# A change to a kernel

A Trainium2 kernel in raw Bass. Each change is traced through the code before it is run; then its result is given, and at the end why.

## The inputs

The reference program's inputs, by name, type and shape:

~~~text
L0_attn_x: float32 [8, 512, 128]
L0_attn_ln0_g: float32 [128]
L0_attn_ln0_b: float32 [128]
L0_attn_ln1_g: float32 [128]
L0_attn_ln1_b: float32 [128]
L0_attn_time_decay: float32 [128]
L0_attn_time_first: float32 [128]
L0_attn_tm_k: float32 [128]
L0_attn_tm_v: float32 [128]
L0_attn_tm_r: float32 [128]
L0_attn_Wk: float32 [128, 128]
L0_attn_Wv: float32 [128, 128]
L0_attn_Wr: float32 [128, 128]
L0_attn_Wo: float32 [128, 128]
L0_attn_cm_k: float32 [128]
L0_attn_cm_r: float32 [128]
L0_attn_Wck: float32 [128, 512]
L0_attn_Wcv: float32 [512, 128]
L0_attn_Wcr: float32 [128, 128]
L0_ffn_ln1_g: float32 [128]
L0_ffn_ln1_b: float32 [128]
L0_ffn_ln2_g: float32 [128]
L0_ffn_ln2_b: float32 [128]
L0_ffn_Wq: float32 [128, 128]
L0_ffn_Wk: float32 [128, 128]
L0_ffn_Wv: float32 [128, 128]
L0_ffn_Wo: float32 [128, 128]
L0_ffn_Wg: float32 [128, 8]
L0_ffn_W1: float32 [8, 128, 512]
L0_ffn_b1: float32 [8, 512]
L0_ffn_W2: float32 [8, 512, 128]
L0_ffn_b2: float32 [8, 128]
~~~

## The kernel

This version passes the check below. Parts that the changes do not touch are left out, as marked.

~~~python
from contextlib import ExitStack
import concourse.bass as bass
from concourse import mybir
F32 = mybir.dt.float32
F32R = mybir.dt.float32r
U32 = mybir.dt.uint32
ALU = mybir.AluOpType
ACT = mybir.ActivationFunctionType
AX_X = mybir.AxisListType.X
P = 128
EPS = 1e-5
VEC = ["L0_attn_ln0_g", "L0_attn_ln0_b", "L0_attn_ln1_g", "L0_attn_ln1_b", "L0_attn_time_decay",
       "L0_attn_time_first", "L0_attn_tm_k", "L0_attn_tm_v", "L0_attn_tm_r", "L0_attn_cm_k",
       "L0_attn_cm_r", "L0_ffn_ln1_g", "L0_ffn_ln1_b", "L0_ffn_ln2_g", "L0_ffn_ln2_b"]
SQUARE = ["L0_attn_Wk", "L0_attn_Wv", "L0_attn_Wr", "L0_attn_Wo", "L0_attn_Wcr",
          "L0_ffn_Wq", "L0_ffn_Wk", "L0_ffn_Wv", "L0_ffn_Wo"]
class Signal:
    def __init__(self, handle, per, start):
        self.sem, self.per, self.start = handle, per, start
    def at(self, b, k):
        return b * self.per + (k + self.start)
    def due(self, b, k):
        return not isinstance(b, int) or self.at(b, k) > self.start
class Chain:
    def __init__(self, engine, handle, per):
        self.engine, self.sem, self.per = engine, handle, per
    def begin(self, b, k=0):
        self.b, self.k = b, k
    def step(self, instruction):
        self.k += 1
        instruction.then_inc(self.sem, 1)
    def wait(self):
        self.engine.wait_ge(self.sem, self.b * self.per + self.k)
    def link(self, instruction):
        self.step(instruction)
        self.wait()
    def end(self):
        assert self.k == self.per, (self.sem, self.k, self.per)
def build(nc, t, out):
    x = t["L0_attn_x"]
    B, T, C = x.shape
    NT = T // P
    F = t["L0_attn_Wck"].shape[1]
    NF = F // P
    E = t["L0_ffn_Wg"].shape[1]
    H, DH = 16, C // 16
    G = 4
    NG = H // G
    HW = P // G
    RS = 3 * DH
    RM = RS + 2
    SCALE = float(DH) ** -0.5
    NEG = -1e38
    assert C == P and T == 512 and E == 8 and NF == 4
    with ExitStack() as ctx:
        def sb(name, shape, dt=F32):
            return ctx.enter_context(nc.sbuf_tensor(name, shape, dt))
        def bank(name, shape):
            return ctx.enter_context(nc.psum_tensor(name, shape, F32))
        def sig(name, per=1, start=0):
            return Signal(ctx.enter_context(nc.semaphore(name)), per, start)
        def sem(name):
            return ctx.enter_context(nc.semaphore(name))
# ... lines 64 to 71 left out
        NV = len(VEC)
# ... lines 73 to 84 left out
        X = sb("X", [P, NT, C])
        Z0 = sb("Z0", [P, NT, C])
        ZA = sb("ZA", [P, NT, C])
        XA = sb("XA", [P, T + 1])
        D = sb("D", [P, T])
        MK = sb("MK", [P, T])
        MV = sb("MV", [P, T])
        MR = sb("MR", [P, T])
        K = sb("K", [P, T])
        V = sb("V", [P, T])
        R = sb("R", [P, T])
        PP = sb("PP", [P, T + 1])
        EE = sb("EE", [P, 4, T])
        EV = sb("EV", [P, T])
        AA = sb("AA", [P, T + 1])
        BB = sb("BB", [P, T + 1])
        N2 = K
        D1 = D
        DD = EV
        N1 = EV
        GT = MV
        Y1 = sb("Y1", [P, NT, C])
        KK = EE
        RT = Z0
        X1 = sb("X1", [P, NT, C])
        Z1 = sb("Z1", [P, NT, C])
        HT = sb("HT", [P, T])
        QA = sb("QA", [P, NT, H, HW])
        KA = sb("KA", [P, NT, H, HW])
        VA = sb("VA", [P, NT, H, HW])
        KT = sb("KT", [P, NG, T], F32R)
# ... lines 116 to 122 left out
        NM = sb("NM", [P, NT, H])
        Q2 = sb("Q2", [P, 2, T], F32R)
        PT = sb("PT", [P, 2 * G, T])
        CT = sb("CT", [P, T])
        RD = sb("RD", [P, NT, G])
        CX = sb("CX", [P, NT, H, DH])
        Z1b = sb("Z1b", [P, NT, C])
        CXT = sb("CXT", [P, T])
        Y3 = sb("Y3", [P, NT, C])
        XZ = sb("XZ", [P, NT, C])
        RES = sb("RES", [P, NT, C])
        ZM = sb("ZM", [P, NT, C])
        MT = sb("MT", [P, T])
        MH = sb("MH", [P, T], F32R)
        ML = sb("ML", [P, T], F32R)
# ... lines 138 to 142 left out
        EX = sb("EX", [P, NT, E])
        PR = sb("PR", [P, NT, E])
        M8 = sb("M8", [P, NT, 8])
        I8 = sb("I8", [P, NT, 8], U32)
        IF = sb("IF", [P, NT, 2])
# ... lines 148 to 151 left out
        WT = sb("WT", [P, NT, E])
        WTT = CXT[0:E, :]
# ... lines 154 to 170 left out
        USES = ["kt2", "qt2", "kt3", "qt3", "q2_1", "wo", "xc", "kk0", "kk1", "q2_2", "kk2", "kk3", "rr", "kv", "zh", "k",
                "kt0", "q2_3", "q", "ZA", "qt0", "K", "V", "R", "kt1", "qt1", "q2_0", "v"]
        def turns_late(u):
            return -1 if u.isupper() else int(u in ("q2_1", "q2_2", "q2_3", "kt2", "qt2", "kt3", "qt3"))
        def use(b, name):
            late, at = turns_late(name), USES.index(name)
            if not isinstance(b, int):
                before = use(3, name) - 3 * len(USES)
                return b * len(USES) + before
            own = b + late
            return sum(0 <= n - turns_late(u) < B and (n < own or i < at)
                       for n in range(-1, own + 1) for i, u in enumerate(USES))
# ... lines 183 to 202 left out
        g_ready = sig("g_ready")
        kk_ready = sig("kk_ready", NF)
        y1x_ready = sig("y1x_ready")
        rt_ready = sig("rt_ready")
# ... lines 207 to 209 left out
        NS = NG * NT * G
# ... lines 211 to 213 left out
        t_taken = sig("t_taken", NS)
        m_ready = sig("m_ready", NG)
        v_full = sig("v_full", NG * NT)
        c_full = sig("c_full", NG)
        ct_ready = sig("ct_ready", NG)
        cx_ready = sig("cx_ready", NG)
        kept = sig("kept")
        X_CTX, X_OUT, X_ROWS, X_LOGITS, X_GATE, X_BIAS = range(6)
        x_full = sig("x_full", 6)
        x_taken = sig("x_taken", 6)
        h_full = sig("h_full", E * NF)
        h_taken = sig("h_taken", E * NF, start=1)
        y_full = sig("y_full", E, start=1)
        y_taken = sig("y_taken", E, start=1)
        SCORES = (0, 4, 4, 4, 4, 0, 0, 0)
        def score_tiles(k):
            return range(sum(SCORES[:k]), sum(SCORES[:k + 1]))
        def expert_chunk(s):
            return divmod((s - 6) % SLOTS, NT)
        c_stats = sig("c_stats")
        c_rstd = sig("c_rstd")
        zm_ready = sig("zm_ready")
        ml_ready = sig("ml_ready")
        ex_ready = sig("ex_ready")
        wt_ready = sig("wt_ready")
        out_done = sig("out_done", 16, start=16)
        dve_h, dve_a, dve_c = sem("dve_h"), sem("dve_a"), sem("dve_c")
        dve_m, dve_x = sem("dve_m"), sem("dve_x")
        pool_h, pool_a, pool_c = sem("pool_h"), sem("pool_a"), sem("pool_c")
        def chunk(ap, c):
            return ap[:, c * P:(c + 1) * P]
        def heads(ap):
            return ap.rearrange("p (c h d) -> p c h d", h=H, d=DH)
        def tokens(ap):
            return ap.rearrange("p (c n) -> p c n", c=NT)
        def apart(engine):
            i = int(engine is nc.gpsimd)
            idle_turn[i] = (idle_turn[i] + 1) % 16
            unread = idle[:, i, idle_turn[i]:idle_turn[i] + 1]
            if engine is nc.gpsimd:
                engine.tensor_tensor(unread, half[:, 0:1], half[:, 0:1], ALU.mult)
            else:
                engine.tensor_copy(unread, half[:, 0:1])
        SLOTS, PER = 8 * NG, 8
        FIRST, FIRST_HEAD = 6, 20
        def roles(tail, head, core, post, first=FIRST):
            for s in range(first, SLOTS):
                yield s, tail, head, core, post, None
            for s in range(FIRST):
                yield s, head, None, tail, core, post
        def over(engine, turn):
            turn(None, 0, None, None, FIRST_HEAD)
            turn(0, 1, None, None)
            turn(1, 2, 0, None)
            with engine.Fori(2, B - 1) as n:
                turn(n, n + 1, n - 1, n - 2)
            turn(B - 1, None, B - 2, B - 3)
            turn(None, None, B - 1, B - 2)
            turn(None, None, None, B - 1)
        def extras(s, *parts):
            for b, table in parts:
                if b is not None:
                    for step in table.get(s, ()):
                        step(b)
# ... lines 278 to 284 left out
            def load(b):
                if x_used.due(b, 0):
                    sp.wait_ge(x_used.sem, x_used.at(b, 0))
                sp.dma_start(X[:, :, :], x[b].rearrange("(c p) n -> p c n", p=P)).then_inc(x_in.sem, 16)
            def store(b):
                sp.wait_ge(y_taken.sem, y_taken.at(b, E))
                sp.dma_start(out[b].rearrange("(c p) n -> p c n", p=P), RES[:, :, :]).then_inc(out_done.sem, 16)
# ... lines 292 to 310 left out
        N_VEC, N_SQ, N_CONST = 16 * (NV + 1), 16 * (len(SQUARE) + 4), 10 + E
        @block.gpsimd
        def _(pool):
# ... lines 314 to 347 left out
            def shift(b, u):
                pool.wait_ge(a_taken, use(b, u) + 1)
                return pool.tensor_tensor(D[:, :], XA[:, 1:T + 1], XA[:, 0:T], ALU.subtract)
            def head_norm(b):
                own_h.begin(b)
                pool.wait_ge(h_stats.sem, h_stats.at(b, 1))
                apart(pool)
                rstd(own_h, mvH, rsH, True).then_inc(h_rstd.sem, 1)
                own_h.end()
            def head_shift(b):
                shift(b, "ZA").then_inc(hd_ready.sem, 1)
            def head_sigmoid(b):
                pool.wait_ge(a_taken, use(b, "R") + 1)
                apart(pool)
                pool.tensor_scalar(R[:, :], R[:, :], 0.5, 0.5, ALU.mult, ALU.add).then_inc(r_ready.sem, 1)
            def side(b):
                pool.wait_ge(exps_ready.sem, exps_ready.at(b, 1))
                pool.tensor_tensor(N2[:, :], EE[:, 3, :], V[:, :], ALU.mult).then_inc(n2_ready.sem, 1)
            def wkv_out(b):
                own_a.begin(b)
                pool.wait_ge(bb_ready.sem, bb_ready.at(b, 1))
                own_a.link(pool.tensor_tensor(D1[:, :], EE[:, 2, :], BB[:, 0:T], ALU.mult))
                pool.tensor_tensor(D1[:, :], D1[:, :], EE[:, 3, :], ALU.add).then_inc(d1_ready.sem, 1)
            def residual(b):
                pool.wait_ge(za_ready.sem, za_ready.at(b, 1))
                pool.tensor_tensor(Y1[:, :, :], Y1[:, :, :], X[:, :, :], ALU.add).then_inc(y1x_ready.sem, 1)
            def sigmoid(b):
                pool.wait_ge(a_taken, use(b, "rr") + 1)
                apart(pool)
                pool.tensor_scalar(RT[:, :, :], RT[:, :, :], 0.5, 0.5, ALU.mult, ALU.add).then_inc(rt_ready.sem, 1)
            def norm_1(b):
                own_a.begin(b, 1)
                pool.wait_ge(a_stats.sem, a_stats.at(b, 1))
                apart(pool)
                rstd(own_a, mvA, rsA, False).then_inc(a_rstd.sem, 1)
            def tail_shift(b):
                shift(b, "xc").then_inc(d_ready.sem, 1)
            def square(b):
                for f in range(NF):
                    pool.wait_ge(a_taken, use(b, f"kk{f}") + 1)
                    pool.tensor_tensor(KK[:, f, :], KK[:, f, :], KK[:, f, :], ALU.mult).then_inc(kk_ready.sem, 1)
            def norm_2(b):
                own_a.begin(b, 2)
                pool.wait_ge(a_stats.sem, a_stats.at(b, 2))
                apart(pool)
                rstd(own_a, mvA, rsA, True).then_inc(a_rstd.sem, 1)
                own_a.end()
            def residual_2(b):
                pool.wait_ge(a_rstd.sem, a_rstd.at(b, 2))
                apart(pool)
                for c in range(NT):
                    last = pool.tensor_scalar(Z1[:, c, :], X1[:, c, :], mvA[:, c, 0:1], rsA[:, 0, c:c + 1],
                                              ALU.subtract, ALU.mult)
                last.then_inc(z1_ready.sem, 1)
            def keep(b):
                pool.wait_ge(z1_ready.sem, z1_ready.at(b, 1))
                if y_taken.due(b - 1, 1):
                    pool.wait_ge(y_taken.sem, y_taken.at(b - 1, 1))
                pool.tensor_tensor(XZ[:, :, :], X1[:, :, :], Z1[:, :, :], ALU.add)
                pool.tensor_scalar(Z1b[:, :, :], Z1[:, :, :], 1.0, None, ALU.mult).then_inc(kept.sem, 1)
            def c_norm(b):
                own_c.begin(b)
                pool.wait_ge(c_stats.sem, c_stats.at(b, 1))
                apart(pool)
                rstd(own_c, mvC, rsC, False).then_inc(c_rstd.sem, 1)
                own_c.end()
            def c_split(b):
                pool.wait_ge(x_taken.sem, x_taken.at(b, X_ROWS + 1))
                pool.tensor_tensor(ML[:, :], MT[:, :], MH[:, :].bitcast(F32), ALU.subtract).then_inc(ml_ready.sem, 1)
            HEAD = {21: (head_norm,), 24.5: (head_shift,), 27.5: (head_sigmoid,)}
            TAIL = {1: (side,), 3.5: (wkv_out,), 9: (norm_1,), 10.5: (tail_shift,), 11.5: (residual,), 13: (square,), 15.5: (sigmoid,), 17: (norm_2,),
                    18: (residual_2,)}
            CORE = {12: (keep,)}
            POST = {0: (c_norm,), 3: (c_split,)}
            def turn(*elements):
                for s, tail, head, core, post, past in roles(*elements):
                    for at in (s, s + 0.5):
                        extras(at, (post, POST), (core, CORE), (tail, TAIL), (head, HEAD))
            over(pool, turn)
        @block.scalar
        def _(act):
            act.wait_ge(s_colT, 1)
            act.activation(cols[:, :], psA[:, 0:NV + E * NF], ACT.Copy).then_inc(s_cols, 1)
            act.wait_ge(s_cols, 1)
            act.activation(wdec[:, :], col["L0_attn_time_decay"], ACT.Exp).then_inc(s_dec, 1)
            act.wait_ge(s_const, N_CONST)
            act.activation(idle_act[:, :], half[:, 0:1], ACT.Copy).then_inc(h_taken.sem, 1)
            def affine(dst, src, g, c):
                return act.activation(dst, src, ACT.Identity, bias=col[c], scale=col[g])
            def head_rows(b):
                act.wait_ge(a_full, use(b, "ZA") + 1)
                affine(XA[:, 1:T + 1], psA[:, :], "L0_attn_ln0_g", "L0_attn_ln0_b").then_inc(a_taken, 1)
            def head_k(b):
                act.wait_ge(a_full, use(b, "K") + 1)
                act.activation(K[:, :], psA[:, :], ACT.Copy).then_inc(a_taken, 1)
            def head_v(b):
                act.wait_ge(a_full, use(b, "V") + 1)
                act.activation(V[:, :], psA[:, :], ACT.Copy).then_inc(a_taken, 1)
            def head_r(b):
                act.wait_ge(a_full, use(b, "R") + 1)
                act.activation(R[:, :], psA[:, :], ACT.Tanh, scale=0.5).then_inc(a_taken, 1)
            def wkv_exps(b):
                act.wait_ge(args_ready.sem, args_ready.at(b, 1))
                act.activation(EE[:, :, :], EE[:, :, :], ACT.Exp).then_inc(exps_ready.sem, 1)
            def rows_1(b):
                act.wait_ge(a_full, use(b, "xc") + 1)
                affine(XA[:, 1:T + 1], psA[:, :], "L0_attn_ln1_g", "L0_attn_ln1_b").then_inc(a_taken, 1)
            def relu(f):
                def step(b):
                    act.wait_ge(a_full, use(b, f"kk{f}") + 1)
                    act.activation(KK[:, f, :], psA[:, :], ACT.Relu).then_inc(a_taken, 1)
                return step
            def receptance(b):
                act.wait_ge(a_full, use(b, "rr") + 1)
                act.activation(RT[:, :, :], tokens(psA[:, :]), ACT.Tanh, scale=0.5).then_inc(a_taken, 1)
            def rows_2(b):
                act.wait_ge(a_full, use(b, "zh") + 1)
                affine(HT[:, :], psA[:, :], "L0_ffn_ln1_g", "L0_ffn_ln1_b").then_inc(a_taken, 1)
            def split_k(b):
                act.wait_ge(a_full, use(b, "k") + 1)
                act.activation(KA[:, :, :, 0:DH].bitcast(F32R), heads(psA[:, :]), ACT.Copy).then_inc(hi_ready.sem, 1)
                act.wait_ge(hi_ready.sem, hi_ready.at(b, 1))
                act.activation(KA[:, :, :, 2 * DH:RS], KA[:, :, :, 0:DH], ACT.Copy).then_inc(hi_copied.sem, 1)
            def split_q(b):
                act.wait_ge(a_full, use(b, "q") + 1)
                act.activation(QA[:, :, :, 0:DH].bitcast(F32R), heads(psA[:, :]), ACT.Copy).then_inc(hi_ready.sem, 1)
                act.wait_ge(hi_ready.sem, hi_ready.at(b, 2))
                act.activation(QA[:, :, :, DH:2 * DH], QA[:, :, :, 0:DH], ACT.Copy).then_inc(hi_copied.sem, 1)
            def take_kt(g):
                def step(b):
                    act.wait_ge(a_full, use(b, f"kt{g}") + 1)
                    act.activation(KT[:, g, :], psA[:, :], ACT.Copy).then_inc(a_taken, 1)
                return step
            def take_qt(g):
                def step(b):
                    act.wait_ge(a_full, use(b, f"qt{g}") + 1)
                    act.activation(Q1[:, g, :], psA[:, :], ACT.Copy).then_inc(a_taken, 1)
                return step
            def take_v(b):
                if v_full.due(b, 0):
                    act.wait_ge(v_full.sem, v_full.at(b, 0))
                act.wait_ge(a_full, use(b, "v") + 1)
                act.activation(VA[:, :, :, 0:DH], heads(psA[:, :]), ACT.Copy).then_inc(a_taken, 1)
            def q2(b, g):
                act.wait_ge(a_full, use(b, f"q2_{g}") + 1)
                act.activation(Q2[:, g % 2, :], psA[:, :], ACT.Copy).then_inc(a_taken, 1)
            def exps(b, g, c, j):
                n = g * NT * G + c * G + j
                if j == 0 and v_full.due(b, g * NT + c - 1):
                    act.wait_ge(v_full.sem, v_full.at(b, g * NT + c - 1))
                act.wait_ge(t_full.sem, t_full.at(b, n + 1))
                act.activation(PT[:, (c % 2) * G + j, :], psT[:, n % 2, :], ACT.Exp,
                               scale=SCALE).then_inc(t_taken.sem, 1)
            def c_ctx(b):
                act.wait_ge(x_full.sem, x_full.at(b, X_CTX + 1))
                act.activation(CXT[:, :], psX[:, :], ACT.Copy).then_inc(x_taken.sem, 1)
            def c_norm(b):
                act.wait_ge(x_full.sem, x_full.at(b, X_ROWS + 1))
                affine(MH[:, :], psX[:, :], "L0_ffn_ln2_g", "L0_ffn_ln2_b")
                affine(MT[:, :], psX[:, :], "L0_ffn_ln2_g", "L0_ffn_ln2_b").then_inc(x_taken.sem, 1)
            def c_gate(b):
                act.wait_ge(x_taken.sem, x_taken.at(b, X_LOGITS + 1))
                act.activation(EX[:, :, :], EX[:, :, :], ACT.Exp).then_inc(ex_ready.sem, 1)
            def c_gate_t(b):
                act.wait_ge(x_full.sem, x_full.at(b, X_GATE + 1))
                act.activation(WTT, psX[0:E, :], ACT.Copy).then_inc(x_taken.sem, 1)
            def gelu(b, e, f):
                if f == 0 and y_full.due(b, e - 1):
                    act.wait_ge(y_full.sem, y_full.at(b, e - 1))
                act.wait_ge(h_full.sem, h_full.at(b, e * NF + f + 1))
                act.activation(H1[:, e % 2, f, :], psT[:, f % 2, :], ACT.Gelu_apprx_tanh,
                               bias=cols[:, NV + e * NF + f:NV + e * NF + f + 1]).then_inc(h_taken.sem, 1)
            HEAD = {23.5: (head_rows,), 26: (head_k,), 26.5: (head_v,), 27: (head_r,)}
            TAIL = {0: (wkv_exps,), 10: (rows_1,), 12: (relu(0),), 12.5: (relu(1),), 14: (relu(2),), 14.5: (relu(3),), 15: (receptance,),
                    19: (rows_2,), 20: (split_k,), 21: (take_kt(0),), 22: (split_q,), 24.5: (take_qt(0),), 28: (take_kt(1),), 28.5: (take_qt(1),), 30.5: (take_v,)}
            CORE = {0.5: (take_kt(2),), 1: (take_qt(2),), 2: (take_kt(3),), 3: (take_qt(3),)}
            POST = {2: (c_norm,), 4: (c_gate,), 13: (c_gate_t,)}
            def turn(*elements):
                for s, tail, head, core, post, past in roles(*elements):
                    g, k = divmod(s, PER)
                    for i in range(2):
                        extras(s + i / 2, (post, POST), (core, CORE), (head, HEAD), (tail, TAIL))
                        if k < NT and core is not None:
                            exps(core, g, k, 2 * i)
                            exps(core, g, k, 2 * i + 1)
                        if k >= NT and post is not None:
                            gelu(post, 2 * g + (k - NT) // 2, (k - NT) % 2 * 2 + i)
                        if k == 5 and i == 0:
                            nxt = core if g + 1 < NG else tail
                            if nxt is not None:
                                q2(nxt, (g + 1) % NG)
                    if s == SLOTS - 1 and core is not None:
                        c_ctx(core)
            over(act, turn)
        @block.tensor
        def _(pe):
            pe.wait_ge(s_ident, 2)
            pe.wait_ge(s_vec, N_VEC)
            pe.transpose(psA[:, 0:NV + E * NF], rows[:, :], ident[0:NV + E * NF, 0:NV + E * NF]).then_inc(s_colT, 1)
            pe.wait_ge(s_cols, 1)
            pe.wait_ge(s_const, N_CONST)
            pe.wait_ge(s_sq, N_SQ)
            def transposes(dst, src):
                for c in range(NT):
                    last = pe.transpose(chunk(dst, c), src[:, c, :], ident[:, :])
                return last
            def to_tokens(dst, src, w):
                for c in range(NT):
                    last = pe.matmul(chunk(dst, c), chunk(src, c), w, start=True, stop=True)
                return last
            def head_rows(b):
                pe.wait_ge(zh_ready.sem, zh_ready.at(b, 1))
                if not isinstance(b, int) or b > 0:
                    pe.wait_ge(a_taken, use(b, "ZA"))
                transposes(psA, ZA).then_inc(a_full, 1)
            def head_k(b):
                pe.wait_ge(hmix_ready.sem, hmix_ready.at(b, 1))
                pe.wait_ge(a_taken, use(b, "K"))
                pe.matmul(psA[:, :], sq["L0_attn_Wk"][:, :], MK[:, :], start=True, stop=True).then_inc(a_full, 1)
            def head_v(b):
                pe.wait_ge(hmix_ready.sem, hmix_ready.at(b, 2))
                pe.wait_ge(a_taken, use(b, "V"))
                pe.matmul(psA[:, :], sq["L0_attn_Wv"][:, :], MV[:, :], start=True, stop=True).then_inc(a_full, 1)
            def head_r(b):
                pe.wait_ge(hmix_ready.sem, hmix_ready.at(b, 3))
                pe.wait_ge(a_taken, use(b, "R"))
                pe.matmul(psA[:, :], sq["L0_attn_Wr"][:, :], MR[:, :], start=True, stop=True).then_inc(a_full, 1)
            def time_mix_out(b):
                pe.wait_ge(g_ready.sem, g_ready.at(b, 1))
                pe.wait_ge(a_taken, use(b, "wo"))
                to_tokens(psA, GT, sq["L0_attn_Wo"][:, :]).then_inc(a_full, 1)
            def rows_1(b):
                pe.wait_ge(za_ready.sem, za_ready.at(b, 1))
                pe.wait_ge(a_taken, use(b, "xc"))
                transposes(psA, ZA).then_inc(a_full, 1)
            def channel_mix_in(f):
                def step(b):
                    if f == 0:
                        pe.wait_ge(mix_ready.sem, mix_ready.at(b, 1))
                    pe.wait_ge(a_taken, use(b, f"kk{f}"))
                    pe.matmul(psA[:, :], chunk(wck, f), MK[:, :], start=True, stop=True).then_inc(a_full, 1)
                return step
            def receptance(b):
                pe.wait_ge(mix_ready.sem, mix_ready.at(b, 2))
                pe.wait_ge(a_taken, use(b, "rr"))
                to_tokens(psA, MR, sq["L0_attn_Wcr"][:, :]).then_inc(a_full, 1)
            def channel_mix_out():
                for c in range(NT):
                    for f in range(NF):
                        last = pe.matmul(chunk(psA, c), chunk(KK[:, f, :], c), wcv[:, f, :],
                                         start=(f == 0), stop=(f == NF - 1))
                return last
            def channel_mix(b):
                pe.wait_ge(kk_ready.sem, kk_ready.at(b, NF))
                pe.wait_ge(a_taken, use(b, "kv"))
                channel_mix_out().then_inc(a_full, 1)
            def rows_2(b):
                pe.wait_ge(za_ready.sem, za_ready.at(b, 2))
                pe.wait_ge(a_taken, use(b, "zh"))
                transposes(psA, ZA).then_inc(a_full, 1)
            def project_k(b):
                pe.wait_ge(a_taken, use(b, "zh") + 1)
                pe.wait_ge(a_taken, use(b, "k"))
                to_tokens(psA, HT, sq["L0_ffn_Wk"][:, :]).then_inc(a_full, 1)
            def project_q(b):
                pe.wait_ge(a_taken, use(b, "q"))
                to_tokens(psA, HT, sq["L0_ffn_Wq"][:, :]).then_inc(a_full, 1)
            def project_v(b):
                pe.wait_ge(a_taken, use(b, "v"))
                to_tokens(psA, HT, sq["L0_ffn_Wv"][:, :]).then_inc(a_full, 1)
            def turn_k(g):
                def step(b):
                    pe.wait_ge(hi_copied.sem, hi_copied.at(b, 1))
                    pe.wait_ge(a_taken, use(b, f"kt{g}"))
                    transposes(psA, KA[:, :, g * G:(g + 1) * G, :].rearrange("p c h w -> p c (h w)")).then_inc(a_full, 1)
                return step
            def turn_q(g):
                def step(b):
                    pe.wait_ge(hi_copied.sem, hi_copied.at(b, 2))
                    pe.wait_ge(a_taken, use(b, f"qt{g}"))
                    transposes(psA, QA[:, :, g * G:(g + 1) * G, :].rearrange("p c h w -> p c (h w)")).then_inc(a_full, 1)
                return step
            def score(b, g, u):
                c, j = divmod(u, G)
                n = g * NT * G + u
                if u == 0:
                    pe.wait_ge(a_taken, use(b, f"qt{g}") + 1)
                if s_taken.due(b, n - 1):
                    pe.wait_ge(s_taken.sem, s_taken.at(b, n - 1))
                r = slice(j * HW, j * HW + RS)
                pe.matmul(psS[:, n % 2, :], chunk(Q1[r, g, :], c), KT[r, g, :],
                          start=True, stop=True).then_inc(s_full.sem, 1)
            def q2(b, g):
                pe.wait_ge(m_ready.sem, m_ready.at(b, g + 1))
                pe.wait_ge(a_taken, use(b, f"q2_{g}"))
                transposes(psA, QA[:, :, g * G:(g + 1) * G, :].rearrange("p c h w -> p c (h w)")).then_inc(a_full, 1)
            def score_t(b, post, g, c, j):
                n = g * NT * G + c * G + j
                if c == 0 and j == 0:
                    pe.wait_ge(a_taken, use(b, f"q2_{g}") + 1)
                    if post is not None and h_taken.due(post, 2 * NF * g):
                        pe.wait_ge(h_taken.sem, h_taken.at(post, 2 * NF * g))
                if t_taken.due(b, n - 1):
                    pe.wait_ge(t_taken.sem, t_taken.at(b, n - 1))
                r = slice(j * HW, j * HW + RM)
                pe.matmul(psT[:, n % 2, :], chunk(KT[r, g, :], c), Q2[r, g % 2, :],
                          start=True, stop=True).then_inc(t_full.sem, 1)
            def times_v(b, g, c):
                pe.wait_ge(t_taken.sem, t_taken.at(b, g * NT * G + (c + 1) * G))
                if c == 0:
                    if cx_ready.due(b, g):
                        pe.wait_ge(cx_ready.sem, cx_ready.at(b, g))
                for j in range(G):
                    r = slice(j * HW, (j + 1) * HW)
                    last = pe.matmul(psV[r, :], VA[:, c, g * G + j, :], PT[:, (c % 2) * G + j, :],
                                     start=(c == 0), stop=(c == NT - 1))
                last.then_inc(v_full.sem, 1)
            def context(b, g):
                pe.wait_ge(ct_ready.sem, ct_ready.at(b, g + 1))
                for c in range(NT):
                    last = pe.transpose(chunk(psV, c), chunk(CT, c), ident[:, :])
                last.then_inc(c_full.sem, 1)
            def c_ctx(b):
                pe.wait_ge(cx_ready.sem, cx_ready.at(b, NG))
                if x_taken.due(b, X_CTX):
                    pe.wait_ge(x_taken.sem, x_taken.at(b, X_CTX))
                transposes(psX, CX[:, :, :, :].rearrange("p c h d -> p c (h d)")).then_inc(x_full.sem, 1)
            def c_out(b):
                pe.wait_ge(x_taken.sem, x_taken.at(b, X_OUT))
                to_tokens(psX, CXT, sq["L0_ffn_Wo"][:, :]).then_inc(x_full.sem, 1)
            def c_norm(b):
                pe.wait_ge(x_taken.sem, x_taken.at(b, X_ROWS))
                pe.wait_ge(zm_ready.sem, zm_ready.at(b, 1))
                transposes(psX, ZM).then_inc(x_full.sem, 1)
            def c_logits(b):
                pe.wait_ge(x_taken.sem, x_taken.at(b, X_LOGITS))
                for c in range(NT):
                    last = pe.matmul(psX[:, c * E:(c + 1) * E], chunk(MT, c), wg[:, :], start=True, stop=True)
                last.then_inc(x_full.sem, 1)
            def c_gate(b):
                pe.wait_ge(wt_ready.sem, wt_ready.at(b, 1))
                pe.wait_ge(x_taken.sem, x_taken.at(b, X_GATE))
                for c in range(NT):
                    last = pe.transpose(chunk(psX[0:E, :], c), WT[:, c, :], ident[:, :])
                last.then_inc(x_full.sem, 1)
            def c_bias(b):
                pe.wait_ge(x_taken.sem, x_taken.at(b, X_BIAS))
                to_tokens(psX, WTT, b2[:, :]).then_inc(x_full.sem, 1)
            def hidden(b, core, e, f):
                n = e * NF + f
                if n == 0:
                    pe.wait_ge(s_w1s, 1)
                if n % (2 * NF) == 0 and core is not None:
                    pe.wait_ge(t_taken.sem, t_taken.at(core, (n // (2 * NF) + 1) * NT * G))
                elif n > 1:
                    pe.wait_ge(h_taken.sem, h_taken.at(b, n - 1))
# ... lines 704 to 707 left out
                if n == 0:
                    pe.wait_ge(ml_ready.sem, ml_ready.at(b, 1))
                pe.matmul(bank, w1h[:, e, w], ML[:, :], start=False, stop=True).then_inc(h_full.sem, 1)
            def expert(b, e, c, f):
                if c == 0 and f == 0:
                    pe.wait_ge(s_w2, 16)
                    pe.wait_ge(h_taken.sem, h_taken.at(b, (e + 1) * NF))
                    pe.wait_ge(y_taken.sem, y_taken.at(b, e))
                last = pe.matmul(chunk(psY, c), chunk(H1[:, e % 2, f, :], c), w2[:, e, f, :],
                                 start=(f == 0), stop=(f == NF - 1))
                if c == NT - 1 and f == NF - 1:
                    last.then_inc(y_full.sem, 1)
            HEAD = {23.5: (head_rows,), 26: (head_k,), 26.5: (head_v,), 27: (head_r,)}
            TAIL = {8: (time_mix_out,), 10: (rows_1,), 12: (channel_mix_in(0),), 12.5: (channel_mix_in(1),),
                    14: (channel_mix_in(2),), 14.5: (channel_mix_in(3),), 15: (receptance,), 15.5: (channel_mix,), 19: (rows_2,),
                    20: (project_k,), 21: (turn_k(0),), 22: (project_q,), 24: (turn_q(0),), 28: (turn_k(1),), 28.5: (turn_q(1),),
                    30.5: (project_v,)}
            CORE = {0.5: (turn_k(2),), 1: (turn_q(2),), 2: (turn_k(3),), 3: (turn_q(3),)}
            POST = {0: (c_out,), 2: (c_norm,), 3: (c_logits,), 12.5: (c_gate,), 13.5: (c_bias,)}
            def turn(*elements):
                for s, tail, head, core, post, past in roles(*elements):
                    g, k = divmod(s, PER)
                    nxt = core if g + 1 < NG else tail
                    tiles = score_tiles(k) if nxt is not None else ()
                    now = (post, POST), (core, CORE), (head, HEAD), (tail, TAIL)
                    e, c = expert_chunk(s)
                    experts = past if s < FIRST else post
                    early, late = c == NT - 1, c == 0
                    if early and experts is not None:
                        for f in range(NF):
                            expert(experts, e, c, f)
                    extras(s, *now)
                    if k < NT:
                        for j in range(G):
                            if core is not None:
                                score_t(core, post, g, k, j)
                            if j >= G - len(tiles):
                                score(nxt, (g + 1) % NG, tiles[j - G + len(tiles)])
                            if not early and not late and experts is not None:
                                expert(experts, e, c, j)
                            if k and j == 1 and core is not None:
                                times_v(core, g, k - 1)
                            if j == 1:
                                extras(s + 0.5, *now)
                    else:
                        for u in tiles[:len(tiles) // 2]:
                            score(nxt, (g + 1) % NG, u)
                        if k == NT and core is not None:
                            times_v(core, g, NT - 1)
                        if k == 5 and nxt is not None:
                            q2(nxt, (g + 1) % NG)
                        if post is not None:
                            hidden(post, core, 2 * g + (k - NT) // 2, (k - NT) % 2 * 2)
                        if not early and not late and experts is not None:
                            for f in range(NF):
                                expert(experts, e, c, f)
                        for u in tiles[len(tiles) // 2:]:
                            score(nxt, (g + 1) % NG, u)
                        extras(s + 0.5, *now)
                        if post is not None:
                            hidden(post, core, 2 * g + (k - NT) // 2, (k - NT) % 2 * 2 + 1)
                        if k == 5 and core is not None:
                            context(core, g)
                    if late and experts is not None:
                        for f in range(NF):
                            expert(experts, e, c, f)
                    if s == SLOTS - 1 and core is not None:
                        c_ctx(core)
            over(pe, turn)
        @block.vector
        def _(dve):
# ... lines 779 to 791 left out
            def split_w1():
                dve.wait_ge(s_w1, 16)
                dve.tensor_copy(w1h[:, :, :], w1).then_inc(s_wrow, 1)
                dve.wait_ge(s_wrow, 4)
                dve.tensor_tensor(w1l[:, :, :], w1, w1h[:, :, :].bitcast(F32), ALU.subtract).then_inc(s_w1s, 1)
            def stats(own, src, st, mv):
                for c in range(NT):
                    last = dve.bn_stats(st[:, c, :], src[:, c, :])
                own.step(last)
                own.wait()
                apart(dve)
                for c in range(NT):
                    last = dve.bn_aggr(mv[:, c, :], st[:, c, :])
                return last
            def normed(dst, src, mv, rs):
                for c in range(NT):
                    last = dve.tensor_scalar(dst[:, c, :], src[:, c, :], mv[:, c, 0:1], rs[:, c:c + 1],
                                             ALU.subtract, ALU.mult)
                return last
            def mix(dst, name):
                return dve.scalar_tensor_tensor(out=dst[:, :], in0=D[:, :], scalar=col[name], in1=XA[:, 0:T],
                                                op0=ALU.mult, op1=ALU.add)
            def head_stats(b):
                own_h.begin(b)
                dve.wait_ge(x_in.sem, x_in.at(b, 16))
                stats(own_h, X, stH, mvH).then_inc(h_stats.sem, 1)
            def head_norm(b):
                dve.wait_ge(h_rstd.sem, h_rstd.at(b, 1))
                normed(ZA, X, mvH, rsH[:, 3, :]).then_inc(zh_ready.sem, 1)
                normed(Z0, X, mvH, rsH[:, 0, :])
            def head_mixes(b):
                dve.wait_ge(hd_ready.sem, hd_ready.at(b, 1))
                for m, n in ((MK, "L0_attn_tm_k"), (MV, "L0_attn_tm_v"), (MR, "L0_attn_tm_r")):
                    mix(m, n).then_inc(hmix_ready.sem, 1)
            def wkv_args(b):
                dve.wait_ge(a_taken, use(b, "K") + 1)
                own_h.link(dve.tensor_tensor_scan(PP[:, 1:T + 1], wrow[:, :], K[:, :], NEG, ALU.add, ALU.max))
                dve.scalar_tensor_tensor(out=EE[:, 0, :], in0=PP[:, 0:T], scalar=wdec[:, 0:1], in1=PP[:, 1:T + 1],
                                         op0=ALU.add, op1=ALU.subtract)
                dve.tensor_tensor(EE[:, 1, :], K[:, :], PP[:, 1:T + 1], ALU.subtract)
                own_h.link(dve.scalar_tensor_tensor(out=DD[:, :], in0=K[:, :], scalar=col["L0_attn_time_first"],
                                                    in1=PP[:, 0:T], op0=ALU.add, op1=ALU.subtract))
                dve.tensor_scalar(EE[:, 2, :], DD[:, :], 0.0, -1.0, ALU.max, ALU.mult)
                dve.tensor_scalar(EE[:, 3, :], DD[:, :], 0.0, None, ALU.min).then_inc(args_ready.sem, 1)
                own_h.end()
            def wkv_bb(b):
                dve.wait_ge(exps_ready.sem, exps_ready.at(b, 1))
                dve.tensor_tensor_scan(BB[:, 1:T + 1], EE[:, 0, :], EE[:, 1, :], 0.0, ALU.mult, ALU.add).then_inc(bb_ready.sem, 1)
            def wkv_ev(b):
                own_a.begin(b)
                dve.wait_ge(a_taken, use(b, "V") + 1)
                own_a.step(dve.tensor_tensor(EV[:, :], EE[:, 1, :], V[:, :], ALU.mult))
            def wkv_aa(b):
                own_a.begin(b, 1)
                own_a.wait()
                own_a.step(dve.tensor_tensor_scan(AA[:, 1:T + 1], EE[:, 0, :], EV[:, :], 0.0, ALU.mult, ALU.add))
            def wkv_out(b):
                own_a.begin(b, 2)
                own_a.wait()
# ... lines 851 to 857 left out
                dve.tensor_tensor(GT[:, :], N1[:, :], D1[:, :], ALU.mult).then_inc(g_ready.sem, 1)
            def stats_1(b):
                own_a.begin(b, 6)
                dve.wait_ge(a_full, use(b, "wo") + 1)
                dve.tensor_tensor(Y1[:, :, :], tokens(psA[:, :]), Z0[:, :, :], ALU.add).then_inc(a_taken, 1)
                dve.wait_ge(a_taken, use(b, "wo") + 1)
                stats(own_a, Y1, stA, mvA).then_inc(a_stats.sem, 1)
            def norm_1(b):
                dve.wait_ge(a_rstd.sem, a_rstd.at(b, 1))
                normed(ZA, Y1, mvA, rsA[:, 0, :]).then_inc(za_ready.sem, 1)
            def mixes(b):
                dve.wait_ge(d_ready.sem, d_ready.at(b, 1))
                for m, n in ((MK, "L0_attn_cm_k"), (MR, "L0_attn_cm_r")):
                    mix(m, n).then_inc(mix_ready.sem, 1)
            def stats_2(b):
                own_a.begin(b, 7)
                dve.wait_ge(rt_ready.sem, rt_ready.at(b, 1))
# ... lines 875 to 883 left out
                own_a.end()
            def norm_2(b):
                dve.wait_ge(a_rstd.sem, a_rstd.at(b, 2))
                normed(ZA, X1, mvA, rsA[:, 3, :]).then_inc(za_ready.sem, 1)
            def split_k(b):
                dve.wait_ge(hi_ready.sem, hi_ready.at(b, 1))
                dve.tensor_tensor(KA[:, :, :, DH:2 * DH], heads(psA[:, :]), KA[:, :, :, 0:DH],
                                  ALU.subtract).then_inc(a_taken, 1)
            def split_q(b):
                dve.wait_ge(hi_ready.sem, hi_ready.at(b, 2))
                dve.tensor_tensor(QA[:, :, :, 2 * DH:RS], heads(psA[:, :]), QA[:, :, :, 0:DH],
                                  ALU.subtract).then_inc(a_taken, 1)
            def maximum(b, g, u):
                c, j = divmod(u, G)
                n = g * NT * G + u
                dve.wait_ge(s_full.sem, s_full.at(b, n + 1))
                dve.tensor_reduce(NM[:, c, g * G + j:g * G + j + 1], psS[:, n % 2, :], AX_X, ALU.max,
                                  negate=True).then_inc(s_taken.sem, 1)
            def maxima_beside_q(b, g):
                own_m.begin(b, g)
                dve.wait_ge(s_taken.sem, s_taken.at(b, (g + 1) * NT * G))
                hs = slice(g * G, (g + 1) * G)
                own_m.link(dve.tensor_copy(QA[:, :, hs, RS].bitcast(F32R), NM[:, :, hs]))
                dve.tensor_tensor(QA[:, :, hs, RS + 1], NM[:, :, hs], QA[:, :, hs, RS],
                                  ALU.subtract).then_inc(m_ready.sem, 1)
            def context_t(b, g):
                dve.wait_ge(v_full.sem, v_full.at(b, (g + 1) * NT))
                dve.tensor_copy(CT[:, :], psV[:, :]).then_inc(ct_ready.sem, 1)
            def context(b, g):
                dve.wait_ge(c_full.sem, c_full.at(b, g + 1))
                if g == 0:
                    own_x.begin(b)
                    if x_full.due(b - 1, X_CTX + 1):
                        dve.wait_ge(x_full.sem, x_full.at(b - 1, X_CTX + 1))
                ctx4 = psV[:, :].rearrange("p (c j w) -> p c j w", c=NT, w=HW)
                own_x.link(dve.reciprocal(RD[:, :, :], ctx4[:, :, :, DH]))
                dve.tensor_tensor(CX[:, :, g * G:(g + 1) * G, :], ctx4[:, :, :, 0:DH],
                                  RD[:, :, :].unsqueeze(3).to_broadcast([P, NT, G, DH]), ALU.mult).then_inc(cx_ready.sem, 1)
                if g == NG - 1:
                    own_x.end()
            def c_ctx(b):
                own_c.begin(b)
                dve.wait_ge(kept.sem, kept.at(b, 1))
                dve.wait_ge(x_full.sem, x_full.at(b, X_OUT + 1))
                dve.tensor_tensor(XZ[:, :, :], tokens(psX[:, :]), XZ[:, :, :], ALU.add)
                dve.tensor_tensor(Y3[:, :, :], tokens(psX[:, :]), Z1b[:, :, :], ALU.add).then_inc(x_taken.sem, 1)
                dve.wait_ge(x_taken.sem, x_taken.at(b, X_OUT + 1))
                stats(own_c, Y3, stC, mvC).then_inc(c_stats.sem, 1)
            def c_norm(b):
                dve.wait_ge(c_rstd.sem, c_rstd.at(b, 1))
                normed(ZM, Y3, mvC, rsC[:, 0, :]).then_inc(zm_ready.sem, 1)
            def bc(v):
                return v.unsqueeze(2).to_broadcast([P, NT, E])
            def c_gate(b):
                own_c.begin(b, 1)
                dve.wait_ge(x_full.sem, x_full.at(b, X_LOGITS + 1))
                logits = psX[:, 0:NT * E].rearrange("p (c e) -> p c e", e=E)
                own_c.link(dve.tensor_reduce(g1[:, :], logits, AX_X, ALU.max))
                dve.tensor_tensor(EX[:, :, :], logits, bc(g1[:, :]), ALU.subtract).then_inc(x_taken.sem, 1)
# ... lines 943 to 968 left out
            def c_bias(b):
                dve.wait_ge(x_full.sem, x_full.at(b, X_BIAS + 1))
                dve.wait_ge(y_taken.sem, y_taken.at(b, 2))
                dve.tensor_tensor(RES[:, :, :], tokens(psX[:, :]), RES[:, :, :], ALU.add).then_inc(x_taken.sem, 1)
            def add_expert(b, e):
                dve.wait_ge(y_full.sem, y_full.at(b, e + 1))
                if e == 0:
                    dve.wait_ge(wt_ready.sem, wt_ready.at(b, 1))
                    dve.wait_ge(out_done.sem, out_done.at(b, 0))
                elif e == 2:
                    dve.wait_ge(x_taken.sem, x_taken.at(b, X_BIAS + 1))
                else:
                    dve.wait_ge(y_taken.sem, y_taken.at(b, e))
                before = XZ if e == 0 else RES
                for c in range(NT):
                    last = dve.scalar_tensor_tensor(out=RES[:, c, :], in0=chunk(psY, c), scalar=WT[:, c, e:e + 1],
                                                    in1=before[:, c, :], op0=ALU.mult, op1=ALU.add)
                last.then_inc(y_taken.sem, 1)
            HEAD = {21: (head_stats,), 23: (head_norm,), 25: (head_mixes,), 29: (wkv_args,)}
            TAIL = {2: (wkv_bb,), 2.5: (wkv_ev,), 3.5: (wkv_aa,), 5: (wkv_out,), 8.5: (stats_1,), 9.5: (norm_1,), 11.5: (mixes,), 16: (stats_2,), 18: (norm_2,),
                    20.5: (split_k,), 22: (split_q,)}
            POST = {0: (c_ctx,), 1.5: (c_norm,), 3: (c_gate,), 6.5: (c_top,), 14.5: (c_bias,)}
            def turn(*elements):
                for s, tail, head, core, post, past in roles(*elements):
                    g, k = divmod(s, PER)
                    nxt = core if g + 1 < NG else tail
                    tiles = score_tiles(k) if nxt is not None else ()
                    now = (post, POST), (tail, TAIL), (head, HEAD)
                    e, c = expert_chunk(s)
                    experts = past if s < FIRST else post
                    if k == 5 and core is not None:
                        context_t(core, g)
                    extras(s, *now)
                    for u in tiles[:len(tiles) // 2]:
                        maximum(nxt, (g + 1) % NG, u)
                    if k < NT:
                        extras(s + 0.5, *now)
                    for u in tiles[len(tiles) // 2:]:
                        maximum(nxt, (g + 1) % NG, u)
                    if k == NT and nxt is not None:
                        maxima_beside_q(nxt, (g + 1) % NG)
                    if k == 6 and core is not None:
                        context(core, g)
                    if k >= NT:
                        extras(s + 0.5, *now)
                    if c == NT - 1 and experts is not None:
                        add_expert(experts, e)
                if elements[0] is None and elements[1] is not None:
                    split_w1()
            over(dve, turn)
_INS = VEC + SQUARE + ["L0_attn_x", "L0_attn_Wck", "L0_attn_Wcv", "L0_ffn_Wg", "L0_ffn_W1", "L0_ffn_b1",
                       "L0_ffn_W2", "L0_ffn_b2"]
def kernel(**inputs):
    import numpy as _np
    import concourse.bacc as _bacc
    from concourse import mybir as _mybir
    from concourse.bass_utils import run_bass_kernel_spmd as _run
    nc = _bacc.Bacc("TRN2", target_bir_lowering=False, num_devices=1)
    arrays, args = {}, {}
    for name in _INS:
        a = _np.ascontiguousarray(inputs[name])
        arrays[f"in_{name}_dram"] = a
        args[name] = nc.dram_tensor(f"in_{name}_dram", a.shape, _mybir.dt.from_np(a.dtype), kind="ExternalInput").ap()
    shape = inputs["L0_attn_x"].shape
    out = nc.dram_tensor("out_0_dram", shape, _mybir.dt.float32, kind="ExternalOutput").ap()
# ... lines 1034 to 1037 left out
~~~

## The check

Each version is built for the chip and then run in the instruction-level simulator with its race detector on. The run must end, and the outputs must be finite and agree with the reference within bounds. A version can fail by a data race, a semaphore race, a deadlock, NaN or inf, wrong values, a read of memory that it has not written, or a refusal by the build. The simulator fills memory that was never written with NaN and refuses most reads of bytes that still belong to an earlier tile.

## Change 1, to the kernel above

~~~diff
--- before.py
+++ after.py
@@ -225,9 +225,10 @@
         h_taken = sig("h_taken", E * NF, start=1)
         y_full = sig("y_full", E, start=1)
         y_taken = sig("y_taken", E, start=1)
-        SCORES = (0, 4, 4, 4, 4, 0, 0, 0)
-        def score_tiles(k):
-            return range(sum(SCORES[:k]), sum(SCORES[:k + 1]))
+        SCORES, SCORES_0 = (2, 4, 4, 3, 3, 0, 0, 0), (0, 4, 4, 4, 4, 0, 0, 0)
+        def score_tiles(g, k):
+            a = SCORES if g else SCORES_0
+            return range(sum(a[:k]), sum(a[:k + 1]))
         def expert_chunk(s):
             return divmod((s - 6) % SLOTS, NT)
         c_stats = sig("c_stats")
@@ -414,7 +415,7 @@
             def c_split(b):
                 pool.wait_ge(x_taken.sem, x_taken.at(b, X_ROWS + 1))
                 pool.tensor_tensor(ML[:, :], MT[:, :], MH[:, :].bitcast(F32), ALU.subtract).then_inc(ml_ready.sem, 1)
-            HEAD = {21: (head_norm,), 24.5: (head_shift,), 27.5: (head_sigmoid,)}
+            HEAD = {20.5: (head_norm,), 23: (head_shift,), 26.5: (head_sigmoid,)}
             TAIL = {1: (side,), 3.5: (wkv_out,), 9: (norm_1,), 10.5: (tail_shift,), 11.5: (residual,), 13: (square,), 15.5: (sigmoid,), 17: (norm_2,),
                     18: (residual_2,)}
             CORE = {12: (keep,)}
@@ -517,7 +518,7 @@
                 act.wait_ge(h_full.sem, h_full.at(b, e * NF + f + 1))
                 act.activation(H1[:, e % 2, f, :], psT[:, f % 2, :], ACT.Gelu_apprx_tanh,
                                bias=cols[:, NV + e * NF + f:NV + e * NF + f + 1]).then_inc(h_taken.sem, 1)
-            HEAD = {23.5: (head_rows,), 26: (head_k,), 26.5: (head_v,), 27: (head_r,)}
+            HEAD = {22.5: (head_rows,), 25: (head_k,), 25.5: (head_v,), 26: (head_r,)}
             TAIL = {0: (wkv_exps,), 10: (rows_1,), 12: (relu(0),), 12.5: (relu(1),), 14: (relu(2),), 14.5: (relu(3),), 15: (receptance,),
                     19: (rows_2,), 20: (split_k,), 21: (take_kt(0),), 22: (split_q,), 24.5: (take_qt(0),), 28: (take_kt(1),), 28.5: (take_qt(1),), 30.5: (take_v,)}
             CORE = {0.5: (take_kt(2),), 1: (take_qt(2),), 2: (take_kt(3),), 3: (take_qt(3),)}
@@ -717,9 +718,9 @@
                                  start=(f == 0), stop=(f == NF - 1))
                 if c == NT - 1 and f == NF - 1:
                     last.then_inc(y_full.sem, 1)
-            HEAD = {23.5: (head_rows,), 26: (head_k,), 26.5: (head_v,), 27: (head_r,)}
+            HEAD = {22.5: (head_rows,), 25: (head_k,), 25.5: (head_v,), 26: (head_r,)}
             TAIL = {8: (time_mix_out,), 10: (rows_1,), 12: (channel_mix_in(0),), 12.5: (channel_mix_in(1),),
-                    14: (channel_mix_in(2),), 14.5: (channel_mix_in(3),), 15: (receptance,), 15.5: (channel_mix,), 19: (rows_2,),
+                    14: (channel_mix_in(2),), 14.5: (channel_mix_in(3),), 15: (receptance,), 16: (channel_mix,), 19: (rows_2,),
                     20: (project_k,), 21: (turn_k(0),), 22: (project_q,), 24: (turn_q(0),), 28: (turn_k(1),), 28.5: (turn_q(1),),
                     30.5: (project_v,)}
             CORE = {0.5: (turn_k(2),), 1: (turn_q(2),), 2: (turn_k(3),), 3: (turn_q(3),)}
@@ -728,7 +729,7 @@
                 for s, tail, head, core, post, past in roles(*elements):
                     g, k = divmod(s, PER)
                     nxt = core if g + 1 < NG else tail
-                    tiles = score_tiles(k) if nxt is not None else ()
+                    tiles = score_tiles((g + 1) % NG, k) if nxt is not None else ()
                     now = (post, POST), (core, CORE), (head, HEAD), (tail, TAIL)
                     e, c = expert_chunk(s)
                     experts = past if s < FIRST else post
@@ -737,13 +738,16 @@
                         for f in range(NF):
                             expert(experts, e, c, f)
                     extras(s, *now)
+                    if k == 0 and not early and not late and experts is not None:
+                        for f in range(NF):
+                            expert(experts, e, c, f)
                     if k < NT:
                         for j in range(G):
                             if core is not None:
                                 score_t(core, post, g, k, j)
                             if j >= G - len(tiles):
                                 score(nxt, (g + 1) % NG, tiles[j - G + len(tiles)])
-                            if not early and not late and experts is not None:
+                            if not early and not late and experts is not None and k > 0:
                                 expert(experts, e, c, j)
                             if k and j == 1 and core is not None:
                                 times_v(core, g, k - 1)
@@ -984,20 +988,22 @@
                     last = dve.scalar_tensor_tensor(out=RES[:, c, :], in0=chunk(psY, c), scalar=WT[:, c, e:e + 1],
                                                     in1=before[:, c, :], op0=ALU.mult, op1=ALU.add)
                 last.then_inc(y_taken.sem, 1)
-            HEAD = {21: (head_stats,), 23: (head_norm,), 25: (head_mixes,), 29: (wkv_args,)}
-            TAIL = {2: (wkv_bb,), 2.5: (wkv_ev,), 3.5: (wkv_aa,), 5: (wkv_out,), 8.5: (stats_1,), 9.5: (norm_1,), 11.5: (mixes,), 16: (stats_2,), 18: (norm_2,),
+            HEAD = {20: (head_stats,), 21.5: (head_norm,), 24: (head_mixes,), 29: (wkv_args,)}
+            TAIL = {2: (wkv_bb,), 2.5: (wkv_ev,), 3.5: (wkv_aa,), 5: (wkv_out,), 8.5: (stats_1,), 9.5: (norm_1,), 11.5: (mixes,), 16.5: (stats_2,), 18: (norm_2,),
                     20.5: (split_k,), 22: (split_q,)}
             POST = {0: (c_ctx,), 1.5: (c_norm,), 3: (c_gate,), 6.5: (c_top,), 14.5: (c_bias,)}
             def turn(*elements):
                 for s, tail, head, core, post, past in roles(*elements):
                     g, k = divmod(s, PER)
                     nxt = core if g + 1 < NG else tail
-                    tiles = score_tiles(k) if nxt is not None else ()
+                    tiles = score_tiles((g + 1) % NG, k) if nxt is not None else ()
                     now = (post, POST), (tail, TAIL), (head, HEAD)
                     e, c = expert_chunk(s)
                     experts = past if s < FIRST else post
                     if k == 5 and core is not None:
                         context_t(core, g)
+                    if k == 5 and c == NT - 1 and experts is not None:
+                        add_expert(experts, e)
                     extras(s, *now)
                     for u in tiles[:len(tiles) // 2]:
                         maximum(nxt, (g + 1) % NG, u)
@@ -1011,7 +1017,7 @@
                         context(core, g)
                     if k >= NT:
                         extras(s + 0.5, *now)
-                    if c == NT - 1 and experts is not None:
+                    if k == 1 and c == NT - 1 and experts is not None:
                         add_expert(experts, e)
                 if elements[0] is None and elements[1] is not None:
                     split_w1()
~~~

### Trace

1. Hunks in order.
- `SCORES`/`SCORES_0`, `score_tiles(g, k)`: score tiles per slot; psS, `s_full`, `s_taken`, NM.
- Pool HEAD: head_norm 21→20.5, head_shift 24.5→23, head_sigmoid 27.5→26.5; rsH, D, R.
- ACT HEAD: head_rows 23.5→22.5, head_k/v/r 26/26.5/27→25/25.5/26; psA, XA, K, V, R, `a_taken`.
- PE HEAD: the same slots, `a_full`; channel_mix 15.5→16; psA, KK.
- PE turn: new tile call; at k=0 the middle expert chunk moves ahead of the j loop; psY.
- DVE HEAD: head_stats 21→20, head_norm 23→21.5, head_mixes 25→24; stats_2 16→16.5; X, ZA, Z0, MK, MV, MR.
- DVE turn: new tile call; add_expert runs early at k=5 and at the end at k=1; RES, `y_taken`.

2. Tile totals. SCORES gives 2+4+4+3+3 = 16 and SCORES_0 gives 0+4·4 = 16, which equals NT·G. PE and DVE both pass `(g + 1) % NG`. At length 2, `j >= G - len(tiles)` holds for j=2,3 with indices 0,1; at length 3, j=1,2,3 gives 0,1,2; at k=4, `tiles[:1]` and `tiles[1:]` give 1+2. Every tile is issued once, in order.

3. Are the operands of group g+1 ready at k=0? Group 1 starts at s=0 with nxt=core. Its `qt1` was taken at 28.5 while that element was tail, and `score` waits `a_taken, use(b, "qt1") + 1` at u=0. Group 2 starts at s=8 after qt2 (slot 1); group 3 at s=16 after qt3 (slot 3). Group 0 uses SCORES_0 and starts at s=25; qt0 is transposed at 24 and taken at 24.5. Each kt precedes its qt in the psA order. Group 0 could not have started at 24 on ACT's take of 24.5 without stalling, and it does not.

4. Can the psS ring lock? Tile n waits for `s_taken.at(b, n - 1)`, so tile u needs u−2 read. Slot 0 issues 0,1; slot 1 issues 2–5; slot 2 6–9; slot 3 10–12; slot 4 13–15. DVE in slot 0 runs c_ctx, which needs `x_full` X_OUT; PE issued c_out in `extras(0)` before any score of the slot. Tile 5 needs tile 3, in DVE's first half of slot 1, ahead of c_norm(1.5). Tile 6 needs 4, behind c_norm, whose `c_rstd` comes from Pool POST 0 on `c_stats`. Slot 3: DVE c_gate needs c_logits, which PE issues in `extras(3)` before tile 10; tile 12 needs tile 10, DVE's first half. Slot 4: tile 13 needs 11, and 15 needs 13. In slots 8 and 16, DVE's stats_1 and stats_2 sit between tiles 0 and 1; PE issued wo or kv in its own `extras` at the slot's start. No cycle appears. `maxima_beside_q` at k=4 still follows tile 15 and waits for all 16.

5. Does psA still follow USES? PE order now: kt2 0.5, qt2 1, kt3 2, qt3 3, q2_1 s=5, wo 8, xc 10, kk0 12, kk1 12.5, q2_2 13, kk2 14, kk3 14.5, rr 15, kv 16, zh 19, k 20, kt0 21, q2_3 21 (after extras), q 22, ZA 22.5, qt0 24, K 25, V 25.5, R 26, kt1 28, qt1 28.5, q2_0 29, v 30.5. That is exactly the USES list, so each `use(b, name)` still counts the uses before it. ACT's entries are in the same order, and the takers of wo, k and q on DVE (8.5, 20.5, 22) agree.

6. kv: PE channel_mix waits `kk_ready` NF and rr taken by ACT at 15. DVE stats_2 at 16.5 comes after; its body is partly left out, but Pool norm_2 (17) and DVE norm_2 (18) remain later. KK is EE; its next writer is wkv_args at 29, and wkv_exps and the next relu come after that, so the later read of KK by half a slot meets nothing.

7. ZA at 21.5: has PE finished reading it for rows_2 (19)? Formerly DVE split_q at 22 preceded the overwrite; now it follows. DVE split_k at 20.5 waits `hi_ready.at(b, 1)`, incremented by ACT after `a_full` of "k", and PE posts that after the zh transposes. The Trainium skill's TensorE page says MATMULs start and complete in program order, so the zh read is done. Closed by split_k. Z0 is RT: its last reader, stats_2, is on DVE at 16.5, and DVE's norm_2 at 18 waits `a_rstd`, which Pool raises after the `a_stats` of stats_2.

8. Start of the head. `turn(None, 0, None, None, FIRST_HEAD)` starts at s=20 and head_stats is at 20, so it is included. DVE waits `x_in`; SP's loop and the increment of `x_used` are left out. The residual that reads X is at 11.5, and the store needs expert 7 in slot 5, both well before 20. Chain: head_stats 20, Pool 20.5 on `h_stats`, head_norm 21.5 on `h_rstd`, PE 22.5 on `zh_ready` and q taken by DVE at 22, ACT 22.5, Pool shift 23, DVE mixes 24, PE K 25. Each link waits for an earlier one.

9. Inside slot 22, PE issues hidden, then `extras(22.5)`, then the second hidden; ACT does gelu, head_rows, gelu. The orders match. Slot 25: ACT takes K before exps 0 and 1, then V; PE issues K, score_t j=0,1, times_v of slot 24's chunk, then V. It matches.

10. Other head buffers. D (also D1) is written at 23; its tail readers ended with mixes at 11.5, and PE passed `mix_ready` before the `a_full` that leads to Pool's wait. MV (GT) was read by PE at 8, MK by 14.5, MR by 15; DVE writes at 24 after waits on later psA uses. K is written at 25; N2 in K was consumed by wkv_out at 5 (partly left out). XA is overwritten at 22.5 after the mixes.

11. Experts. c from `(s - 6) % 32` gives k=0→2, 1→3, 2→0, 3→1, 4→2, 5→3, 6→0, 7→1. At k=0 c=2 runs once before the loop, and `k > 0` blocks the second call; its four f stay consecutive, so the bank-wide clearing of bits by a starting matmul (the skill's PSUM page) hits only finished chunks.

12. add_expert: c=3 only at k=1 and 5, so each expert is added once. At k=5 DVE waits `y_full` after context_t. PE issues those matmuls first in the slot, behind slot k=4 only, whose needs from DVE (such as `s_taken`, and `mix_ready` and `wt_ready` in slot 12) are already issued. e=1 at s=13 precedes c_bias 14.5, e=2 at 17 follows it. e=7 is at s=5 on `past`. The RES chain keeps its waits, and PE's next c=0 write to psY waits `y_taken`.

13. Chains and `apart`: own_h (head_stats, wkv_args) and own_a (stats_2 begins at 7) keep their relative order and counts; the order of apart calls is unchanged.

14. No fault was found. The riskiest new access is DVE's earlier overwrite of ZA ahead of split_q, closed by `dve.wait_ge(hi_ready.sem, hi_ready.at(b, 1))` in split_k. Residual doubt lies in the SP loop and the omitted parts of c_top and stats_2. The forecast is a pass.

Verdict before the run: it passes the check (chance of passing: 88 in 100).

### Result

The version passed the check.

## Why change 1 passed

A near version failed with a data race:

~~~text
RaceCondition: Single-core race (core 0)
READ(RES) without proper synchronization with prior op WRITE(RES) which is DVE instruction #375, but this READ is only synchronized with DVE instructions through #372.
Prior Instruction I-6508 : DVE TensorScalarPtr wait:S[y_taken]>=R[DVE_tmp_6434] out=[dt.float32@RES_set:[[512, 128], [1, 128]]] in=[dt.float32@psY_set:[[512, 128], [1, 128]], dt.float32@WT_set+1:[[32, 128], [1, 1]], dt.float32@RES_set:[[512, 128], [1, 128]]] op0=AluOpType.mult reverse0=False op1=AluOpType.add reverse1=False apply_transpose=False is_tensor_scalar_addr=False is_scalar_tensor_tensor=True is_tensor_tensor_scan=False negate_second_output=False 
[cut]
~~~

From that version to this one:

~~~diff
--- before.py
+++ after.py
@@ -1018,5 +1018,5 @@
                     if k >= NT:
                         extras(s + 0.5, *now)
-                    if c == NT - 1 and experts is not None:
+                    if k == 1 and c == NT - 1 and experts is not None:
                         add_expert(experts, e)
                 if elements[0] is None and elements[1] is not None:
~~~

The easiest place to break was the moved `add_expert`. The change adds a call under `if k == 5 and c == NT - 1` ahead of `extras(s, *now)` and keeps the one at the end of the slot. `expert_chunk` gives c=3 only at k=1 (s=9, 17, 25, 1: experts 0, 2, 4, 6) and k=5 (s=13, 21, 29, 5: experts 1, 3, 5, 7). With `if k == 1 and c == NT - 1` on the late call, each expert is added once.

The near version lacks `k == 1`, so an odd expert is added twice in its slot. The second call waits again for `y_taken.at(b, e)`, which the previous expert already met, not for the first call's own increment. Its read of RES is therefore unordered with the first call's write. The message fits: the prior write is a DVE instruction on RES and psY waiting on `y_taken`, and its scalar operand `WT_set+1` is `WT[:, c, e:e + 1]` at c=0, e=1, so it is chunk 0 of expert 1, the first expert to be added twice in an element. The reading instruction is in the part cut from the message. The deciding rule comes from the code and the message: a repeated accumulation on the Vector engine needs a wait that covers the write just before it, or an explicit drain. The Trainium skill agrees that the Vector engine's drain does not make a same-engine read after write safe. A doubled add would also raise `y_taken` by 12 per element instead of 8 (effect not run).

On a chip. No chip run of this version is shown, and a pass in the simulator leaves that open.

The trace in hindsight. The forecast was right. Step 12 decided it: "c=3 only at k=1 and 5, so each expert is added once" recounts correctly, and it is the property the near version lost. The trace did not spell out what dropping `k == 1` would do, and step 14 ranked the ZA overwrite as riskiest; its closure through split_k holds. Steps 6, 8 and 10 touch left-out parts of stats_2, the SP loop and wkv_out. The pass settles those doubts for the simulator only.

To carry over. When an accumulating Vector engine call is moved to an earlier point for some slots, check that the old call's condition excludes exactly those slots, and that each call is ordered by a wait or an explicit drain after the write of the one just before it.
